# A change to a kernel

A Trainium2 kernel in Tile. Each change is traced through the code before it is run; then its result is given, and at the end why.

## The inputs

From the reference program:

~~~python
kernel_name = 'mk_adaln_ffn_d4_seqx_r4_280c99'
~~~

The reference program's inputs, by name, type and shape:

~~~text
x: float32 [32, 64, 512]
itok_B_1_198: int32 [32]
itok_B_0_7: int32 [32]
itok_B_0_6: int32 [32]
itok_Bx257_0_4111: int32 [32, 257]
itok_B_37_3939: int32 [32]
L0_cond_weights: float32 [200, 64, 64]
L0_ffn_ln1_w: float32 [512]
L0_ffn_ln2_w: float32 [512]
L0_ffn_kv_d_w: float32 [512, 128]
L0_ffn_q_d_w: float32 [512, 128]
L0_ffn_k_u_w: float32 [128, 256]
L0_ffn_v_u_w: float32 [128, 512]
L0_ffn_q_u_w: float32 [128, 256]
L0_ffn_rope_k_w: float32 [512, 256]
L0_ffn_rope_q_w: float32 [128, 256]
L0_ffn_o_w: float32 [512, 512]
L0_ffn_sh_gate: float32 [512, 256]
L0_ffn_sh_up: float32 [512, 256]
L0_ffn_sh_down: float32 [256, 512]
L0_ffn_r_gate: float32 [7, 512, 256]
L0_ffn_r_up: float32 [7, 512, 256]
L0_ffn_r_down: float32 [7, 256, 512]
L0_ffn_router_w: float32 [512, 7]
L0_ffn_router_b: float32 [7]
L1_cond_weights: float32 [8, 64, 64]
L1_ffn_gate_w: float32 [32, 512]
L1_ffn_gate_b: float32 [32]
L1_ffn_w_gate: float32 [32, 512, 256]
L1_ffn_b_gate: float32 [32, 256]
L1_ffn_w_up: float32 [32, 512, 256]
L1_ffn_b_up: float32 [32, 256]
L1_ffn_w_down: float32 [32, 256, 512]
L1_ffn_b_down: float32 [32, 512]
L2_cond_W: float32 [512, 512]
L2_cond_A: float32 [8, 16, 512]
L2_cond_Bm: float32 [8, 512, 16]
L2_cond_scalings: float32 [8]
L2_ffn_gamma: float32 [512]
L2_ffn_beta: float32 [512]
L2_ffn_mu: float32 [512, 16, 128]
L2_ffn_scale: float32 [1]
L2_ffn_W1: float32 [16, 512, 128]
L2_ffn_b1: float32 [16, 128]
L2_ffn_W2: float32 [16, 128, 512]
L2_ffn_b2: float32 [16, 512]
L3_cond_Wq: float32 [512, 512]
L3_cond_Wk: float32 [256, 512]
L3_cond_Wv: float32 [256, 512]
L3_cond_Wo: float32 [512, 512]
L3_cond_q_norm_scale: float32 [64]
L3_cond_k_norm_scale: float32 [64]
L3_cond_k_blocks: float32 [4112, 4, 16, 64]
L3_cond_v_blocks: float32 [4112, 4, 16, 64]
L3_ffn_weight: float32 [512, 512]
L3_ffn_bias: float32 [512]
~~~

## The kernel

This version passes the check below. Parts that the changes do not touch are left out, as marked.

~~~python
from contextlib import ExitStack
from functools import partial
import numpy as np
import concourse.bass as bass
import concourse.tile as tile
from concourse import mybir
F32 = mybir.dt.float32
BF16 = mybir.dt.bfloat16
F16 = mybir.dt.float16
I32 = mybir.dt.int32
U32 = mybir.dt.uint32
AF = mybir.ActivationFunctionType
ALU = mybir.AluOpType
AX = mybir.AxisListType
PSUM = bass.MemoryType.PSUM
DRAM = bass.MemoryType.DRAM
P = 128
B, T, D = 32, 64, 512
NT = B * T // P
# ... lines 20 to 24 left out
UNIT = 320
# ... lines 26 to 29 left out
KB = 21
NK = KB * BLK
CH = NK // 3
_GROUPS = ("cst", "cst01", "cst3")
def _consts():
# ... lines 35 to 51 left out
    inv = f(1.0) / f(10000.0) ** (np.arange(0, 16, 2, dtype=f) / f(16))
# ... lines 53 to 65 left out
def _rope_table():
    f = np.float32
    inv = f(1.0) / f(10000.0) ** (np.arange(32, dtype=f) / f(32))
# ... lines 69 to 73 left out
def _layout(i):
# ... lines 75 to 102 left out
    def experts(gate, up, down, *more):
        e = gate.shape[0]
        g = gate.reshape(e, 4, P, 256).transpose(0, 2, 1, 3).reshape(e * P, 1024)
# ... lines 106 to 110 left out
    a["w_r1"] = _chunks(i["L1_ffn_gate_w"].T)
# ... lines 112 to 116 left out
    a["w_2"] = _chunks(i["L2_cond_W"].T)
    a["w_a"] = _chunks(i["L2_cond_A"].reshape(P, D).T)
    a["w_b"] = i["L2_cond_Bm"].transpose(0, 2, 1).reshape(P, D)
# ... lines 120 to 123 left out
    a["mu"] = _chunks(i["L2_ffn_mu"].reshape(D, 2048))
    a["mu_s"] = i["L2_ffn_mu"].reshape(D, 2048).T
    a["w1"] = i["L2_ffn_W1"].reshape(16, 4, P, P).transpose(2, 1, 0, 3).reshape(P, 4, 2048)
    a["b1"] = i["L2_ffn_b1"].reshape(1, 2048)
    a["w2"] = i["L2_ffn_W2"].transpose(1, 0, 2)
    b2 = np.zeros((4, 32, D), np.float32)
    b2[:, 0:4] = i["L2_ffn_b2"].reshape(4, 4, D).transpose(1, 0, 2)
    a["b2"] = b2.reshape(P, D)
    wq = i["L3_cond_Wq"].reshape(2, 2, 2, 64, D).transpose(0, 2, 1, 3, 4).reshape(D, D)
    a["w_q3"] = _chunks(wq.T)
    a["w_kv3"] = _chunks(np.concatenate([i["L3_cond_Wk"], i["L3_cond_Wv"]], 0).T)
    a["w_o3"] = _chunks(i["L3_cond_Wo"].T.reshape(2, 2, 2, 64, D).transpose(0, 2, 1, 3, 4).reshape(D, D))
# ... lines 136 to 142 left out
    a["bias3"] = i["L3_ffn_bias"].reshape(1, D)
    return {k: np.ascontiguousarray(v) for k, v in a.items()}
class Prog:
    def __init__(self, tc, a, ctx):
        self.tc, self.nc, self.a = tc, tc.nc, a
        self.const = ctx.enter_context(tc.tile_pool(name="const", bufs=1))
        self.dram = ctx.enter_context(tc.tile_pool(name="scratch", bufs=1, space=DRAM))
        self.named = {}
        self.constants(self.const, "cst")
        self.flip = 0
        self.ident = self.c("ident")
        self.ones = self.c("ones")
    def constants(self, pool, group):
        t = self.load(pool, group)
        at = 0
        for name, v in _consts()[group].items():
            self.named[name] = t[:, at : at + v.shape[1]]
            at += v.shape[1]
    def c(self, name):
        return self.named[name]
    def load_x(self, pool, src, i, bufs, later=False):
        t = pool.tile([P, D], F32, name="xt", bufs=bufs)
        self.dma(t, src[i * P : (i + 1) * P, :], later=later)
        return t
    def dma(self, out, in_, eng=None, later=True):
        ins = (eng or self.nc.sync).dma_start(out=out, in_=in_)
        if later:
            self.tc.keep_in_program_order(ins)
    def results(self, pool):
        zero = pool.tile([P, D], F32, name="zero")
        self.nc.vector.memset(zero, 0.0)
        self.ys = {}
        todo = []
        for E, C, V in ((E0, C0, V0), (E1, C1, V1)):
            t = self.dram.tile([E * C + V * P, D], F32, name=f"ys{E}")
            todo += [(t, r) for r in range(E * C, E * C + V * P, 8 * P)]
            self.ys[E] = t
        def step():
            if todo:
                t, r = todo.pop(0)
                self.dma(
                    t[r : r + 8 * P, :].rearrange("(v p) d -> p v d", p=P),
# ... lines 185 to 190 stand in the diff
        self.flip ^= 1
        if self.flip:
            self.nc.scalar.copy(out, in_)
        else:
            self.nc.vector.tensor_copy(out, in_)
    def load(self, pool, name, eng=None, later=False):
        t = pool.tile(list(self.a[name].shape), F32, name=f"sb_{name}")
        self.dma(t, self.a[name], eng, later)
        return t
    def load_bcast(self, pool, name, dt=F32, parts=P, eng=None, later=False):
        n = self.a[name].shape[1]
        t = pool.tile([parts, n], dt, name=f"bc_{name}")
        self.dma(t, self.a[name][0].partition_broadcast(parts), eng, later)
        return t
# ... lines 205 to 213 left out
    def gather(self, out, src, idx, bound=None, later=False):
        kw = {} if bound is None else dict(bounds_check=bound, oob_is_err=False)
        ins = self.nc.gpsimd.indirect_dma_start(
            out=out, out_offset=None, in_=src, in_offset=bass.IndirectOffsetOnAxis(ap=idx, axis=0), **kw
        )
        if later:
            self.tc.keep_in_program_order(ins)
    def transpose4(self, ps, pool, src, name, scale=None, bufs=None, keep=None, pin=False):
        nc = self.nc
        tp = ps.tile([P, 4, P], F32, name="tp", tag="tp", **({} if bufs is None else dict(bufs=bufs)))
        for c in range(4):
            ins = nc.tensor.transpose(tp[:, c, :], src[:, c * P : (c + 1) * P], self.ident)
            if pin and c == 0:
                self.tc.keep_in_program_order(ins)
        out = pool.tile([P, 4, P], F32, name=name, **({} if keep is None else dict(bufs=keep)))
        if scale is None:
            self.evac(out, tp)
        else:
            nc.vector.tensor_tensor(out, tp, scale.unsqueeze(2).to_broadcast([P, 4, P]), ALU.mult)
        return out
# ... lines 234 to 253 left out
    def cond_weights(self, pool, src, idx, i, out=None):
        w = pool.tile([P, 64], F32, name="wsel")
        self.gather(w, self.a[src], idx[:, i : i + 1], later=out is not None)
        if out is None:
# ... lines 258 to 261 left out
def layer0(g, w3, pool3):
    tc, nc, a = g.tc, g.nc, g.a
    with ExitStack() as ctx:
        keep = ctx.enter_context(tc.tile_pool(name="l0keep", bufs=1))
        g.constants(keep, "cst01")
        clear = g.results(keep)
        xs = g.stream("x0")
        ln2 = g.load(keep, "ln2")
        m = Moe(g, ctx, keep, E0, K0, C0, V0, "w_e0", W0, l0_expert, ln2)
        with ExitStack() as c1:
# ... lines 272 to 274 left out
            x = [g.load_x(sb, a["x"], i, 5) for i in range(3)]
# ... lines 276 to 305 left out
        w3["sb"] = ctx.enter_context(tc.tile_pool(name="l3p", bufs=1))
        bridge = Bridge(g, xs)
        combined = m.run(xs, Side(g, (layer3_ahead(g, pool3, w3), bridge.work(), layer3_tables(g, w3)), w3))
        m.beyond()
        return bridge, combined
class Front:
    def __init__(self, g, sb, ps, w, br, ln2, at, m, x, xs):
        self.g, self.sb, self.ps, self.w, self.br, self.ln2 = g, sb, ps, w, br, ln2
        self.at, self.m, self.x, self.xs = at, m, x, xs
        self.held = {}
# ... lines 316 to 319 left out
    def turn(self, src, dst, act, scale=None):
        nc = self.g.nc
        tp = self.ps.tile([P, 4, P], F32, name="tp", tag="one")
        for c in range(4):
            nc.tensor.transpose(tp[:, c, :], src[:, c * P : (c + 1) * P], self.g.ident)
        if scale is not None:
            nc.vector.tensor_tensor(dst, tp, scale.unsqueeze(2).to_broadcast([P, 4, P]), ALU.mult)
        elif act:
            nc.scalar.copy(dst, tp)
        else:
            nc.vector.tensor_copy(dst, tp)
    def mix(self, i):
        g, nc, sb = self.g, self.g.nc, self.sb
# ... lines 333 to 336 left out
        o = self.ps.tile([P, D], F32, name="mix", tag="one")
# ... lines 338 to 341 left out
    def norm_turn(self, i):
        (xn,) = self.take(i, "xn")
        xnT = self.sb.tile([P, 4, P], F32, name="xnT")
        self.turn(xn, xnT, False, self.w["ln1"])
        self.keep(i, xnT=xnT)
    def latents(self, i):
        nc, w = self.g.nc, self.w
        (xnT,) = self.take(i, "xnT")
        lp = self.ps.tile([P, 2, P], F32, name="lp", tag="one")
# ... lines 351 to 358 left out
    def qkv(self, i):
        g, nc, sb, w = self.g, self.g.nc, self.sb, self.w
        xnT, lat = self.take(i, "xnT", "lat")
# ... lines 362 to 399 left out
    def scores(self, i):
        g, nc, sb = self.g, self.g.nc, self.sb
        qT, kT = self.take(i, "qT", "kT")
        s = sb.tile([P, 16, 64], F32, name="s")
        mask = g.c("causal").unsqueeze(1).to_broadcast([P, 4, 64])
        for rr in range(2):
            sp = self.ps.tile([P, 2, D], F32, name="sp", tag="big", bufs=2)
            for r2 in range(2):
                q0 = 32 * (2 * rr + r2)
                for c in range(4):
                    for b in range(2):
                        cols = slice(64 * b, 64 * b + 64)
# ... lines 412 to 460 left out
        g, nc, sb = self.g, self.g.nc, self.sb
# ... lines 462 to 475 left out
    def gate_up(self, i):
        g, nc, sb, w = self.g, self.g.nc, self.sb, self.w
# ... lines 478 to 490 left out
        for ic in range(2):
            for j in range(2):
                for c in range(4):
                    at = j * 256 + ic * P
# ... lines 495 to 543 left out
class Moe:
    def __init__(self, g, ctx, keep, E, K, C, V, wname, wlen, act, scale):
        self.g, self.keep, self.E, self.K, self.C, self.V = g, keep, E, K, C, V
        self.wname, self.wlen, self.act, self.scale = wname, wlen, act, scale
        tc = g.tc
        self.tiles = E * C // P
        self.rows = g.stream(f"rows{E}")
        self.ys = g.ys[E]
        self.slot = g.const.tile([P, NT, K], I32, name=f"slot{E}")
        self.gates = g.const.tile([P, NT, K], F32, name=f"gates{E}")
        self.vals = keep.tile([P, NT, 8], F32, name=f"vals{E}")
        self.chosen = keep.tile([P, NT, K], F32, name=f"chosen{E}")
        self.place = keep.tile([P, NT, K], F32, name=f"place{E}")
        self.idx = keep.tile([P, NT, 8], U32, name=f"idx{E}")
        self.pre = keep.tile([P, NT + 1, E], F32, name=f"pre{E}")
        self.count = keep.tile([P, E], F32, name=f"count{E}")
        self.stok = keep.tile([P, self.tiles], I32, name=f"stok{E}")
        self.wp = ctx.enter_context(tc.tile_pool(name=f"ew{E}", bufs=3, reuse_waits="tile"))
        self.wts = {}
# ... lines 563 to 570 left out
        self.bank, self.at = bank, at
# ... lines 572 to 574 left out
    def mark(self, sb, ps, tok, sl, slot, ov, i, n, tiles):
        nc, iota, K = self.g.nc, self.g.c("iota"), self.K
# ... lines 577 to 600 left out
    def put(self, sb, i, n):
        g, nc, E, K, C = self.g, self.g.nc, self.E, self.K, self.C
# ... lines 603 to 614 left out
        at = self.at[:, 0 : n * E].rearrange("p (n e) -> p n e", n=n)
# ... lines 616 to 620 left out
        slot = self.slot[:, i : i + n, :]
# ... lines 622 to 643 left out
    def beyond(self):
        g, nc, tc, E, K, V = self.g, self.g.nc, self.g.tc, self.E, self.K, self.V
# ... lines 646 to 653 left out
        with tc.If(n > 0), ExitStack() as ctx:
# ... lines 655 to 673 left out
            for i in range(NT):
# ... lines 675 to 681 left out
                at = sb.tile([P, 1, K], F32, name="vat")
# ... lines 683 to 710 left out
            for t in range(V):
# ... lines 712 to 715 left out
                xT = g.transpose4(ps, sb, xr, "vxT", self.scale)
                wg, wu, wd, bias = self.parts(wt)
# ... lines 718 to 721 left out
                nc.sync.dma_start(out=self.ys[r : r + P, :], in_=yo)
# ... lines 723 to 727 left out
    def run(self, xs, per_tile):
        g, nc, tc, E, K, C = self.g, self.g.nc, self.g.tc, self.E, self.K, self.C
        units = E * C // UNIT
        with ExitStack() as ctx:
# ... lines 732 to 734 left out
            def turn(p):
                xT = sb.tile([P, 4, 2 * UNIT], F32, name="xT", bufs=2)
                for j in range(5):
                    tp = ps.tile([P, 4, P], F32, name="tp", tag="tp")
                    for c in range(4):
                        nc.tensor.transpose(tp[:, c, :], xrs[5 * p + j][:, c * P : (c + 1) * P], g.ident)
                    out = xT[:, :, j * P : (j + 1) * P]
                    if self.scale is None:
                        g.evac(out, tp)
                    else:
                        nc.vector.tensor_tensor(
                            out, tp, self.scale.unsqueeze(2).to_broadcast([P, 4, P]), ALU.mult
                        )
                xTs[p] = xT
            def into(u):
                wg, wu, _, bias = self.parts(self.weights(u * UNIT // C))
                xT = xTs[u // 2][:, :, (u % 2) * UNIT : (u % 2 + 1) * UNIT]
                hT = sb.tile([P, 2, UNIT], F32, name="hT", bufs=3)
                for ic in range(2):
                    gu = []
                    for wj in (wg, wu):
                        o = ps.tile([P, UNIT], F32, name="gu", tag="gu", bufs=4)
                        for c in range(4):
                            nc.tensor.matmul(
                                o, wj[:, c, ic * P : (ic + 1) * P], xT[:, c, :], start=c == 0, stop=c == 3
                            )
                        gu.append(o)
                    self.act(g, sb, hT[:, ic, :], *gu, None if bias is None else bias[:, ic::2])
                hTs[u] = hT
            def out_of(t):
# ... lines 765 to 780 left out
                nc.sync.dma_start(out=self.ys[t * P : (t + 1) * P, :], in_=yo)
                per_tile(sb, ps, t)
            pairs = units // 2
            turn(0)
            for u in range(units):
# ... lines 786 to 795 left out
                if u % 2 == 1:
                    out_of(5 * p)
                    out_of(5 * p + 1)
                    if p + 1 < pairs:
                        turn(p + 1)
            for j in (2, 3, 4):
                out_of(5 * (pairs - 1) + j)
            if isinstance(per_tile, Side):
                per_tile.finish()
        def combined(pool, i, bufs, x=None):
            if x is None:
                x = g.load_x(pool, xs, i, bufs)
            for k in range(K):
                yk = pool.tile([P, D], F32, name="yk", bufs=4 if K == K1 else 6)
# ... lines 810 to 815 stand in the diff
    def __init__(self, g, xs):
        self.g, self.xs, self.ctx = g, xs, ExitStack()
        self.pool = self.ctx.enter_context(
            g.tc.tile_pool(name="bridge", bufs=1, side="right", reuse_waits="tile")
        )
        self.weights = [self.pool.tile([P, P], F32, name=f"wbd{i}") for i in range(NT)]
        self.x = []
    def work(self):
        g = self.g
        for i in range(NT):
            g.cond_weights(self.pool, "wc1", g.at1, i, self.weights[i])
            yield
        for i in range(self.AHEAD):
            self.ahead()
            yield
    def ahead(self):
        if len(self.x) < NT:
            self.x.append(self.g.load_x(self.pool, self.xs, len(self.x), self.AHEAD + 1, True))
    def close(self):
        self.ctx.close()
class Side:
    def __init__(self, g, works, w):
        self.g, self.works, self.w = g, works, w
    def __call__(self, sb, ps, t):
        self.w["ps"] = ps
        for work in self.works:
            next(work, None)
    def finish(self):
        for work in self.works:
            for _ in work:
                pass
def layer1(g, bridge, combined, beside, w2):
    tc, nc, a = g.tc, g.nc, g.a
    with ExitStack() as ctx:
        keep = ctx.enter_context(tc.tile_pool(name="l1keep", bufs=1, reuse_waits="tile"))
        g.constants(keep, "cst01")
        xin, xs = g.stream("x1in"), g.stream("x1")
        bd = g.load(keep, "b_d1")
        m = Moe(g, ctx, keep, E1, K1, C1, V1, "w_e1", W1R, l1_expert, None)
        with ExitStack() as c1:
# ... lines 856 to 860 left out
            bank, at = (ps.tile([P, 512], F32, name=k, tag=k, bufs=1) for k in ("tok", "at"))
            m.begin(sb, bank, at)
            groups = {3: 4, 7: 4, 11: 4, 13: 2, 14: 1, 15: 1}
            for i in range(NT):
                if i in (9, 12):
                    m.weights(i // 12)
                x = combined(sb, i, 3, bridge.x[i])
                bridge.ahead()
                nc.sync.dma_start(out=xin[i * P : (i + 1) * P, :], in_=x)
                o = ps.tile([P, D], F32, name="mm", tag="mm")
                nc.tensor.matmul(o, bridge.weights[i], x, start=True, stop=True)
                c = sb.tile([P, D], F32, name="c")
                nc.scalar.copy(c, o)
# ... lines 874 to 881 left out
                for last in (i - 1, i) if i == NT - 1 else (i - 1,):
                    if last in groups:
                        m.put(sb, last + 1 - groups[last], groups[last])
# ... lines 885 to 887 left out
        gates, vals = m.gates, m.vals
        nc.vector.tensor_tensor(
            gates, vals[:, :, 0:K1], vals[:, :, 0:1].to_broadcast([P, NT, K1]), ALU.subtract
        )
        nc.scalar.activation(gates, gates, AF.Exp)
        tot = keep.tile([P, NT], F32, name="tot1")
        nc.vector.tensor_reduce(tot, gates, AX.X, ALU.add)
        nc.vector.reciprocal(tot, tot)
        nc.vector.tensor_tensor(gates, gates, tot.unsqueeze(2).to_broadcast([P, NT, K1]), ALU.mult)
        def add_down_bias(sb, ps, i):
            if i >= NT:
                w2["sb"], w2["ps"] = sb, ps
                next(beside, None)
                return
            gm = sb.tile([P, K1, E1], F32, name="gm")
            for k in range(K1):
                nc.vector.tensor_scalar(
                    gm[:, k, :], g.c("iota")[:, 0:E1], m.chosen[:, i, k : k + 1], gates[:, i, k : k + 1],
# ... lines 906 to 908 left out
            nc.vector.tensor_reduce(gs, gm.rearrange("p k e -> p e k"), AX.X, ALU.add)
            gp = ps.tile([E1, P], F32, name="gp", tag="tp")
            nc.tensor.transpose(gp, gs, g.ident)
            gT = sb.tile([E1, P], F32, name="gT")
            nc.scalar.copy(gT, gp)
            o = ps.tile([P, D], F32, name="y", tag="y")
            nc.tensor.matmul(o, gT, bd, start=True, stop=True)
            x = g.load_x(sb, xin, i, 2)
            nc.vector.tensor_tensor(x, x, o, ALU.add)
            nc.sync.dma_start(out=xs[i * P : (i + 1) * P, :], in_=x)
        combined = m.run(xs, add_down_bias)
        m.beyond()
        return combined
def layer2_ahead(g, first, pool, w):
    nc, a = g.nc, g.a
    names = ("w_2", "w_a", "w_b", "mu", "w1")
    for k in names:
        w[k] = (pool if k in ("mu", "w1") else first).tile(list(a[k].shape), F32, name=f"sb_{k}", tag=f"sb_{k}")
    w["mask"] = pool.tile([P, B], F32, name="mask2")
    w["cmu"] = cmu = pool.tile([P, 16], F32, name="cmu")
    for k in names:
        for c in range(4 if k in ("mu", "w1") else 1):
            part = slice(None) if k not in ("mu", "w1") else (slice(None), slice(c, c + 1))
            g.dma(w[k][part], a[k][part])
            yield
    sb = w["sb"]
# ... lines 935 to 938 left out
    yield
    nc.vector.tensor_copy(adf, ad)
    sp = w["ps"].tile([P, 1], F32, name="sp2", tag="y")
# ... lines 942 to 944 left out
    nc.vector.tensor_scalar(w["mask"], adf, g.c("pd16"), sc, ALU.is_equal, ALU.mult)
    yield
    cs = pool.tile([P, 16], F32, name="cs2")
    for e in range(16):
        m = sb.tile([P, D], F32, name="mus", bufs=2)
        g.dma(m, a["mu_s"][e * P : (e + 1) * P, :])
        nc.scalar.activation(m, m, AF.Square, accum_out=cs[:, e : e + 1])
        yield
    cn = g.power(pool, cs, "half", "cn")
    yield
    nc.vector.tensor_scalar(cn, cn, 1e-12, None, ALU.max)
    nc.vector.reciprocal(cmu, cn)
    nc.vector.tensor_scalar(cmu, cmu, scale, None, ALU.mult)
def layer2(g, w, combined, first, w3):
    tc, nc, a = g.tc, g.nc, g.a
    with ExitStack() as ctx:
        pool = lambda name, bufs, **kw: ctx.enter_context(
            tc.tile_pool(name=name, bufs=bufs, reuse_waits="tile", **kw)
        )
        wp = pool("l2w", 1)
        sb = pool("l2sb", 1)
        s2 = pool("l2s2", 2)
        ps = pool("l2ps", 2, space=PSUM)
        xs, xb = g.stream("x2"), g.stream("x2b")
# ... lines 969 to 1178 stand in the diff
def layer3_ahead(g, pool, w):
    tc, nc, a = g.tc, g.nc, g.a
    w["kpos"] = pool.tile([P, B], F32, name="kpos")
    w["gidx"] = pool.tile([P, 3 * B], I32, name="gidx")
    w["oidx"] = pool.tile([P, 3 * B], I32, name="oidx")
    w["tab"] = g.dram.tile([P, 2, NT, 128], F32, name="tab3")
    w["wqT"] = g.dram.tile([P, 4, D], BF16, name="wqT")
    w["wsb"] = g.dram.tile([P, D], F32, name="wsb")
    sb = w["sb"]
    ps = w["ps"]
    g.constants(sb, "cst3")
    start = g.per_half(sb, "kvlen2")
    kvl = g.load_bcast(sb, "kvlen", I32)
    ki = sb.tile([B, 1], I32, name="ki")
# ... lines 1193 to 1196 left out
    yield
    w["ridx"] = ridx = sb.tile([P, NT], I32, name="ridx")
    nc.vector.tensor_scalar(ridx, start, g.c("pm64"), None, ALU.add)
    def blocks(ki, parts, n, name):
# ... lines 1201 to 1205 left out
        for k, src in enumerate((lo, ki)):
# ... lines 1207 to 1210 left out
            out.append(f)
        return out
    kl, s0, ws = blocks(kvl, P, B, "c")
    nc.vector.scalar_tensor_tensor(w["kpos"], s0, 16.0, kl, ALU.mult, ALU.subtract)
    off0 = sb.tile([P, B], F32, name="off0")
    nc.vector.scalar_tensor_tensor(off0, ws, -16.0, kl, ALU.mult, ALU.add)
    yield
    _, s0p, wsp = blocks(ki, B, 1, "p")
# ... lines 1219 to 1221 left out
    slots = sb.tile([B, KB + 5], F32, name="slots")
# ... lines 1223 to 1225 left out
    yield
    for j in range(KB + 5):
# ... lines 1228 to 1232 left out
        if j % 8 == 7:
            yield
    yield
    bp = ps.tile([KB, B], F32, name="bT", tag="tp")
    nc.tensor.transpose(bp, blk[:, 0:KB], g.ident[0:B, 0:B])
    bT = sb.tile([KB, B], F32, name="bTs")
    nc.vector.tensor_copy(bT, bp)
# ... lines 1240 to 1245 left out
    yield
    dw = sb.tile([B, B, 5], F32, name="dw")
    nc.vector.tensor_tensor(
        dw, g.ident[0:B, 0:B].unsqueeze(2).to_broadcast([B, B, 5]),
        blk[:, KB:].unsqueeze(1).to_broadcast([B, B, 5]), ALU.mult,
    )
    wp = ps.tile([P, B * 5], F32, name="wblk", tag="tp")
    nc.tensor.matmul(wp, g.ones[0:B, :], dw.rearrange("p a b -> p (a b)"), start=True, stop=True)
# ... lines 1254 to 1256 left out
    nc.vector.tensor_tensor(
        t.rearrange("p (a b) -> p a b", b=5), g.c("bj").rearrange("p (a b) -> p a b", b=5),
        off0.unsqueeze(2).to_broadcast([P, B, 5]), ALU.subtract,
# ... lines 1260 to 1264 left out
    yield
    later = []
    for at, n in ((0, P), (P, B * 5 - P)):
        tp = ps.tile([P, 2, P], F32, name="wrT", tag="tp")
        nc.tensor.transpose(tp[0:n, 0, :], wr[:, at : at + n], g.ident)
# ... lines 1270 to 1276 left out
        same = sb.tile([n, B * 5], F32, name=f"same{at}")
# ... lines 1278 to 1283 left out
    lp = ps.tile([P, B * 5], F32, name="later", tag="tp")
    for k, (ok, same) in enumerate(later):
        nc.tensor.matmul(lp, ok, same, start=k == 0, stop=k == 1)
# ... lines 1287 to 1300 left out
    nc.vector.tensor_reduce(sc, wt, AX.X, ALU.max, apply_absolute_value=True)
# ... lines 1302 to 1308 left out
    for c in range(4):
# ... lines 1310 to 1312 left out
        tp = ps.tile([P, 4, P], BF16, name="wtp", tag="tp")
# ... lines 1314 to 1316 left out
        dg = sb.tile([P, P], F32, name="dg3", bufs=2)
        nc.vector.tensor_scalar(dg, g.ident, sc[:, c : c + 1], None, ALU.mult)
        sp = ps.tile([P, P], F32, name="sp3", tag="tp")
        nc.tensor.matmul(sp, g.ones, dg, start=True, stop=True)
# ... lines 1321 to 1323 left out
def layer3_tables(g, w):
# ... lines 1325 to 1327 left out
    sb = w["sb"]
    norm = []
# ... lines 1330 to 1333 left out
    for q in range(0, NT, 4):
        cs = sb.tile([P, 4, 64], F32, name="cs3", bufs=2)
# ... lines 1336 to 1348 left out
def layer3(g, w, xs, xb):
    tc, nc, a = g.tc, g.nc, g.a
    new = g.dram.tile([N, D], F32, name="newkv")
    with ExitStack() as ctx:
        pool = lambda name, bufs, **kw: ctx.enter_context(
            tc.tile_pool(name=name, bufs=bufs, reuse_waits="tile", **kw)
# ... lines 1355 to 1357 left out
        def fetch(i):
            if i < NT:
                x[i] = g.load_x(xp, xs, i, 4, later=True)
# ... lines 1361 to 1385 left out
        with ExitStack() as c1:
# ... lines 1387 to 1395 left out
            xT, held, turned = {}, [], {}
            def turn(i):
                if i < NT:
                    xT[i] = g.transpose4(ps, sb, x[i], "xT3", bufs=3, keep=LAG + 3, pin=True)
                    fetch(i + 4)
            def heads(ps, i, q):
                tp = ps.tile([P, 4, P], F32, name="tp", tag="tp", bufs=3)
# ... lines 1403 to 1462 left out
        sb = pool("l3sb", 2)
        ps = pool("l3ps", 3, space=PSUM)
# ... lines 1465 to 1477 left out
        last = 2 * B - 1
# ... lines 1479 to 1518 left out
    def add():
        o = out.rearrange("p (h z d) -> p h z d", z=2, d=32)
        for z, op in ((0, ALU.subtract), (1, ALU.add)):
            g.tc.keep_in_program_order(
                nc.vector.tensor_tensor(o[:, :, z, :], tc_[:, :, z, :], ts[:, :, 1 - z, :], op)
            )
        return out
    return add
class Attend:
    def __init__(self, g, w, sb, ps, kvs, qT, xb):
        self.g, self.w, self.sb, self.ps, self.kvs, self.qT, self.xb = g, w, sb, ps, kvs, qT, xb
        self.kT, self.s, self.pT, self.oT, self.masks = {}, {}, {}, {}, {}
        self.products, self.rest = [], []
    def where(self, s):
        return s // 4, s // 2 % 2, s % 2
    def keys(self, s):
        g, nc = self.g, self.g.nc
        i, gp, half = self.where(s)
# ... lines 1537 to 1546 left out
    def mask(self, b):
# ... lines 1548 to 1550 left out
        mask = self.sb.tile([P, NK], F32, name="mask3", bufs=4)
        nc.vector.tensor_scalar(mask, sq, 16384.0, NEG, ALU.is_gt, ALU.mult)
        return mask
    def scores(self, s):
        nc, sb = self.g.nc, self.sb
        i, gp, half = self.where(s)
# ... lines 1557 to 1577 left out
    def turn(self, s, j):
        nc = self.g.nc
        pp = self.ps.tile([CH, 3, P], F32, name="pT", tag="tp", bufs=3)
        for c in range(3):
            nc.tensor.transpose(pp[:, c, :], self.s[s][j][:, c * CH : (c + 1) * CH], self.g.ident)
        pT = self.sb.tile([CH, 3, P], F32, name="pTs", bufs=6)
        if j == 0:
            nc.scalar.copy(pT, pp)
        else:
            nc.vector.tensor_copy(pT, pp)
        self.pT.setdefault(s, []).append(pT)
# ... lines 1589 to 1592 left out
    def values(self, s):
        nc = self.g.nc
        i, gp, half = self.where(s)
# ... lines 1596 to 1599 left out
        for c in range(3):
            for j in range(2):
                at = 256 + (2 * gp + j) * 64
# ... lines 1603 to 1614 left out
    def product(self, i, c):
        g, nc, sb, w = self.g, self.g.nc, self.sb, self.w
        if c == 0:
            self.yp = self.ps.tile([P, D], F32, name="y3", tag="y3", bufs=1)
            self.xt = g.load_x(sb, self.xb, i, 3)
        yp, x = self.yp, self.xt
        nc.tensor.matmul(yp, self.oT[i][:, c // 2, c % 2, :], w["w_o3"][:, c, :], start=c == 0, stop=c == 3)
        if c < 3:
            return
        sc = sb.tile([P, 1], F32, name="xsc")
        nc.vector.tensor_reduce(sc, yp, AX.X, ALU.max, apply_absolute_value=True)
        nc.vector.tensor_scalar(sc, sc, 1.0 / 127.0, 1e-12, ALU.mult, ALU.max)
        ri = sb.tile([P, 1], F32, name="xri")
        nc.vector.reciprocal(ri, sc)
        y = sb.tile([P, D], F32, name="y3s", bufs=1)
        yq = sb.tile([P, D], BF16, name="yq")
        round_int8(nc, y, yq, yp, ri)
        def turn():
            tp = self.ps.tile([P, 4, P], BF16, name="qtp", tag="tp", bufs=3)
            for c in range(4):
                nc.tensor.transpose(tp[:, c, :], yq[:, c * P : (c + 1) * P], w["idb"])
            self.yT = sb.tile([P, 4, P], BF16, name="yT")
            nc.scalar.copy(self.yT, tp)
        def finish():
            acc = self.ps.tile([P, D], F32, name="acc3", tag="acc", bufs=1)
            for c in range(4):
                nc.tensor.matmul(acc, self.yT[:, c, :], w["wqT"][:, c, :], start=c == 0, stop=c == 3)
            o = sb.tile([P, D], F32, name="out3")
            nc.vector.scalar_tensor_tensor(o, acc, sc, w["wsb"], ALU.mult, ALU.mult)
            nc.vector.tensor_tensor(o, o, x, ALU.add)
            nc.sync.dma_start(out=g.a["out"][i * P : (i + 1) * P, :], in_=o)
        self.rest += [lambda: None, turn, finish]
def program(tc, a):
    with ExitStack() as ctx:
        g = Prog(tc, a, ctx)
        w3 = {}
        pool3 = ctx.enter_context(tc.tile_pool(name="w3", bufs=1))
        bridge, combined = layer0(g, w3, pool3)
        first = ctx.enter_context(tc.tile_pool(name="w2a", bufs=1, reuse_waits="tile"))
        with tc.tile_pool(name="w2", bufs=1, reuse_waits="tile") as pool:
# ... lines 1655 to 1675 left out
~~~

## The check

Each version is built for the chip and then run in the instruction-level simulator with its race detector on. The run must end, and the outputs must be finite and agree with the reference within bounds. A version can fail by a data race, a semaphore race, a deadlock, NaN or inf, wrong values, a read of memory that it has not written, or a refusal by the build. The simulator fills memory that was never written with NaN and refuses most reads of bytes that still belong to an earlier tile. Tile gives a tile its slot at its first write; tiles of one tag take their slots in the order in which the code first writes them, while other ready work may be reordered; a deadlock over slots is found when the kernel is built. The race detector takes semaphore waits and drains, with what follows from them, as order. Queue order serves between TensorE's matmuls and transposes, except in the row-tile case below; on another engine it does not order a compute instruction's write after an earlier compute instruction's read, whatever the distance. It also counts as data races, when nothing orders them, two engines on one PSUM bank and 32-partition quadrant, reads included; two matmuls from different row tiles of one tiling mode into one bank and quadrant; and two Pool instructions in which different Q7 cores both read or both write the same 16 partitions, the cores being counted from each operand's start partition. A wait on an engine's compute instruction covers its earlier compute instructions. Most reads of SBUF or PSUM bytes last written under another tensor's name are refused, padding included.

## Change 1, to the kernel above

~~~diff
--- before.py
+++ after.py
@@ -185,6 +185,11 @@
                     zero.unsqueeze(1).to_broadcast([P, 8, D]),
                 )
         return step
+    def pin(self, ins):
+        self.tc.keep_in_program_order(ins)
+    def first(self, at, ins):
+        if at == 0:
+            self.pin(ins)
     def stream(self, name):
         return self.dram.tile([N, D], F32, name=name)
     def evac(self, out, in_):
@@ -810,6 +815,17 @@
                 g.gather(yk, self.ys, self.slot[:, i, k : k + 1])
                 nc.vector.scalar_tensor_tensor(x, yk, self.gates[:, i, k : k + 1], x, ALU.mult, ALU.add)
             return x
+        def fetch(pool, i, bufs):
+            x = g.load_x(pool, xs, i, bufs)
+            adds = []
+            for k in range(K):
+                yk = pool.tile([P, D], F32, name="yk", bufs=4)
+                g.gather(yk, self.ys, self.slot[:, i, k : k + 1])
+                adds.append(partial(add, x, yk, self.gates[:, i, k : k + 1]))
+            return x, adds
+        def add(x, yk, gate):
+            g.pin(nc.vector.scalar_tensor_tensor(x, yk, gate, x, ALU.mult, ALU.add))
+        combined.fetch = fetch
         return combined
 class Bridge:
     AHEAD = 4
@@ -969,210 +985,293 @@
         x = [combined(sb, 0, 3), combined(sb, 1, 3)]
         for k in ("gamma", "beta"):
             w[k] = g.load_bcast(wp, k)
-        yp = [l2_lora(g, w, sb, s2, ps, x[i], i) for i in range(2)]
+        yp = [Lora(g, w, sb, s2, ps, x[i], i).run() for i in range(2)]
         xn = l2_norm(g, w, sb, s2, yp[0])
         w["b1"] = g.load_bcast(wp, "b1", eng=nc.scalar, later=True)
         for k in ("w2", "b2"):
             w[k] = g.load(wp, k, nc.scalar, True)
         w["bias3"] = g.load_bcast(wp, "bias3", eng=nc.scalar, later=True)
+        xnT, nn = g.transpose4(ps, s2, xn[0], "xnT2"), xn[1]
+        xn = l2_norm(g, w, sb, s2, yp[1])
         last = None
-        for i in range(NT):
-            xnT, nn = g.transpose4(ps, s2, xn[0], "xnT2"), xn[1]
-            if last is None:
-                xn = l2_norm(g, w, sb, s2, yp[1])
-            def ahead():
-                if i + 1 < NT:
-                    yp = l2_lora(g, w, sb, s2, ps, x[i + 1], i + 1)
+        for i in range(NT + 1):
+            soft = Softmaxes(g, w, sb, s2, ps, xnT) if i < NT else None
+            mix = Mix(g, w, sb, s2, ps, x[i - 1], *last) if last else None
+            adds = []
+            if last and i + 1 < NT:
+                t, adds = combined.fetch(sb, i + 1, 3)
+                x.append(t)
+            if soft:
+                for q in range(4):
+                    soft.logits(q)
+                    soft.over_rows(q)
+                    if q > 0:
+                        soft.divide(q - 1)
+            if i == 0:
+                z = Mix(g, w, sb, s2, ps, None, None, None, xnT, nn, None)
+            else:
+                z = mix if mix.z is None else None
+            if z:
+                z.hidden(0)
+            if soft:
+                soft.divide(3)
+            for add in adds[0:2]:
+                add()
+            if z:
+                z.hidden(1)
+            if soft:
+                soft.highest()
+            for add in adds[2:4]:
+                add()
+            if z:
+                z.hidden(2)
+            if soft:
+                soft.over_slots()
+            if z:
+                z.hidden(3)
+            if mix:
+                lora = Lora(g, w, sb, s2, ps, x[i + 1], i + 1) if i + 1 < NT else None
+                if lora:
+                    lora.turn()
+                mix.turn(0)
+                mix.sums()
+                mix.turn(1)
+                mix.dispatch(0)
+                if lora:
+                    lora.adapter()
+                mix.turn(2)
+                if lora:
+                    norm = l2_norm_pieces(g, w, sb, s2, lora.product())
+                    next(norm)
                     if i + 2 == NT:
                         w3["w_kv3"] = first.tile([P, 4, D], F32, name="w_kv3", tag="sb_w_2")
                         g.dma(w3["w_kv3"], a["w_kv3"])
                         w3["x3"] = [first.tile([P, D], F32, name="x3", tag=f"sb_{k}") for k in ("w_a", "w_b")]
                         for j in range(2):
                             g.dma(w3["x3"][j], xs[j * P : (j + 1) * P, :])
-                    return l2_norm(g, w, sb, s2, yp)
-            lT, eT = [], []
-            for q in range(4):
-                lT.append(l2_logits(g, w, s2, ps, xnT, q))
-                eT.append(l2_over_rows(g, s2, lT[q]))
-            z = l2_hidden(g, w, sb, ps, xnT, nn) if last is None else None
-            l2_over_slots(g, sb, s2, ps, lT)
-            if last is not None:
-                xn = l2_mix(g, w, sb, s2, ps, *last, x[i - 1], xs, xb, i - 1, ahead)
-            if i + 2 < NT:
-                x.append(combined(sb, i + 2, 3))
-            last = eT, lT, xnT, nn, z
-        l2_mix(g, w, sb, s2, ps, *last, x[NT - 1], xs, xb, NT - 1, lambda: None)
+                mix.total()
+                mix.combine(0)
+                if lora:
+                    next(norm)
+                mix.dispatch(1)
+                mix.turn(3)
+                mix.project(0)
+                mix.combine(1)
+                if lora:
+                    xn = next(norm)
+                mix.dispatch(2)
+                mix.project(1)
+                mix.combine(2)
+                mix.dispatch(3)
+                mix.project(2)
+                mix.combine(3)
+            before = xnT, nn
+            if i + 1 < NT:
+                xnT, nn = g.transpose4(ps, s2, xn[0], "xnT2", pin=True), xn[1]
+            if mix:
+                mix.bias()
+                mix.project(3)
+                mix.finish(xs, xb, i - 1)
+            last = (soft.eT, soft.lT, *before, z.z if i == 0 else None) if soft else None
         return xs, xb
-def l2_lora(g, w, sb, s2, ps, x, i):
-    nc = g.nc
-    xT = g.transpose4(ps, sb, x, "fT")
-    ap = ps.tile([P, 2, T], F32, name="ap2", tag="tp")
-    for c in range(4):
-        nc.tensor.matmul(
-            ap.rearrange("p b t -> p (b t)"), w["w_a"][:, c, :], xT[:, c, :], start=c == 0, stop=c == 3
-        )
-    am = s2.tile([P, 2, T], F32, name="am")
-    nc.vector.tensor_tensor(
-        am, ap, w["mask"][:, 2 * i : 2 * i + 2].unsqueeze(2).to_broadcast([P, 2, T]), ALU.mult
-    )
-    yp = ps.tile([P, D], F32, name="yp", tag="mm")
-    for c in range(4):
-        nc.tensor.matmul(yp, xT[:, c, :], w["w_2"][:, c, :], start=c == 0, stop=False)
-    nc.tensor.matmul(yp, am.rearrange("p b t -> p (b t)"), w["w_b"], start=False, stop=True)
-    return yp
+class Lora:
+    def __init__(self, g, w, sb, s2, ps, x, i):
+        self.g, self.w, self.sb, self.s2, self.ps, self.x, self.i = g, w, sb, s2, ps, x, i
+    def turn(self):
+        g, nc = self.g, self.g.nc
+        tp = self.ps.tile([P, 4, P], F32, name="tp", tag="tp")
+        for c in range(4):
+            g.first(c, nc.tensor.transpose(tp[:, c, :], self.x[:, c * P : (c + 1) * P], g.ident))
+        self.xT = self.sb.tile([P, 4, P], F32, name="fT")
+        nc.scalar.copy(self.xT, tp)
+    def adapter(self):
+        g, nc, w, i = self.g, self.g.nc, self.w, self.i
+        ap = self.ps.tile([P, 2, T], F32, name="ap2", tag="tp")
+        for c in range(4):
+            g.first(c, nc.tensor.matmul(
+                ap.rearrange("p b t -> p (b t)"), w["w_a"][:, c, :], self.xT[:, c, :], start=c == 0, stop=c == 3
+            ))
+        self.am = self.s2.tile([P, 2, T], F32, name="am")
+        g.pin(nc.vector.tensor_tensor(
+            self.am, ap, w["mask"][:, 2 * i : 2 * i + 2].unsqueeze(2).to_broadcast([P, 2, T]), ALU.mult
+        ))
+    def product(self):
+        g, nc, w = self.g, self.g.nc, self.w
+        yp = self.ps.tile([P, D], F32, name="yp", tag="mm")
+        for c in range(4):
+            g.first(c, nc.tensor.matmul(yp, self.xT[:, c, :], w["w_2"][:, c, :], start=c == 0, stop=False))
+        nc.tensor.matmul(yp, self.am.rearrange("p b t -> p (b t)"), w["w_b"], start=False, stop=True)
+        return yp
+    def run(self):
+        self.turn()
+        self.adapter()
+        return self.product()
 def l2_norm(g, w, sb, s2, yp):
+    *_, out = l2_norm_pieces(g, w, sb, s2, yp)
+    return out
+def l2_norm_pieces(g, w, sb, s2, yp):
     nc = g.nc
     st = s2.tile([P, 6], F32, name="st")
-    nc.vector.bn_stats(st, yp)
+    g.pin(nc.vector.bn_stats(st, yp))
     mv = s2.tile([P, 2], F32, name="mv")
     nc.vector.bn_aggr(mv, st)
     ve = s2.tile([P, 1], F32, name="ve")
-    nc.vector.tensor_scalar(ve, mv[:, 1:2], 1e-5, None, ALU.add)
+    g.pin(nc.vector.tensor_scalar(ve, mv[:, 1:2], 1e-5, None, ALU.add))
     rs = g.power(s2, ve, "nhalf", "rs")
+    yield
     xl = sb.tile([P, D], F32, name="xl")
-    nc.vector.tensor_scalar(xl, yp, mv[:, 0:1], rs, ALU.subtract, ALU.mult)
+    g.pin(nc.vector.tensor_scalar(xl, yp, mv[:, 0:1], rs, ALU.subtract, ALU.mult))
     nc.gpsimd.tensor_tensor(xl, xl, w["gamma"], ALU.mult)
     nc.gpsimd.tensor_tensor(xl, xl, w["beta"], ALU.add)
     xn = sb.tile([P, D], F32, name="xn2")
     ss = s2.tile([P, 1], F32, name="ss2")
     nc.scalar.activation(xn, xl, AF.Square, accum_out=ss)
     nn = g.power(s2, ss, "half", "nn")
-    nc.vector.tensor_scalar(nn, nn, 1e-12, None, ALU.max)
+    yield
+    g.pin(nc.vector.tensor_scalar(nn, nn, 1e-12, None, ALU.max))
     rn = s2.tile([P, 1], F32, name="rn")
     nc.vector.reciprocal(rn, nn)
-    nc.vector.tensor_scalar(xn, xl, rn, None, ALU.mult)
-    return xn, nn
-def l2_hidden(g, w, sb, ps, xnT, nn):
-    nc = g.nc
-    z = []
-    for q in range(4):
+    g.pin(nc.vector.tensor_scalar(xn, xl, rn, None, ALU.mult))
+    yield xn, nn
+class Softmaxes:
+    def __init__(self, g, w, sb, s2, ps, xnT):
+        self.g, self.w, self.sb, self.s2, self.ps, self.xnT = g, w, sb, s2, ps, xnT
+        self.lT, self.eT = [], []
+    def logits(self, q):
+        g, nc, w = self.g, self.g.nc, self.w
+        lp = self.ps.tile([P, 4, P], F32, name="lp2", tag="mm")
+        for e in range(4):
+            for c in range(4):
+                g.first(e + c, nc.tensor.matmul(
+                    lp[:, e, :], w["mu"][:, c, (4 * q + e) * P : (4 * q + e + 1) * P], self.xnT[:, c, :],
+                    start=c == 0, stop=c == 3,
+                ))
+        lT = self.s2.tile([P, 4, P], F32, name="lT", bufs=8)
+        g.pin(nc.vector.tensor_tensor(
+            lT, lp, w["cmu"][:, 4 * q : 4 * q + 4].unsqueeze(2).to_broadcast([P, 4, P]), ALU.mult
+        ))
+        self.lT.append(lT)
+        if q == 1:
+            self.mx = self.sb.tile([P, 4, P], F32, name="mx")
+        if q > 0:
+            g.pin(nc.vector.tensor_tensor(self.mx, self.lT[0] if q == 1 else self.mx, lT, ALU.max))
+        if q == 3:
+            mx = self.mx
+            g.pin(nc.vector.tensor_tensor(mx[:, 0:2], mx[:, 0:2], mx[:, 2:4], ALU.max))
+            g.pin(nc.vector.tensor_tensor(mx[:, 0], mx[:, 0], mx[:, 1], ALU.max))
+    def over_rows(self, q):
+        g, nc = self.g, self.g.nc
+        l3 = self.lT[q].rearrange("p e (b t) -> p (e b) t", b=2)
+        eT = self.s2.tile([P, 4, P], F32, name="eT", bufs=6)
+        m = self.s2.tile([P, 8], F32, name="m2")
+        g.pin(nc.vector.tensor_reduce(m, l3, AX.X, ALU.max))
+        g.pin(nc.vector.tensor_tensor(
+            eT.rearrange("p e (b t) -> p (e b) t", b=2), l3, m.unsqueeze(2).to_broadcast([P, 8, T]), ALU.subtract
+        ))
+        nc.scalar.activation(eT, eT, AF.Exp)
+        self.eT.append(eT)
+    def divide(self, q):
+        g, nc = self.g, self.g.nc
+        e3 = self.eT[q].rearrange("p e (b t) -> p (e b) t", b=2)
+        inv = self.s2.tile([P, 8], F32, name="inv")
+        g.pin(nc.vector.tensor_reduce(inv, e3, AX.X, ALU.add))
+        g.pin(nc.vector.reciprocal(inv, inv))
+        nc.gpsimd.tensor_tensor(e3, e3, inv.unsqueeze(2).to_broadcast([P, 8, T]), ALU.mult)
+    def highest(self):
+        g, nc = self.g, self.g.nc
+        tp = self.ps.tile([P, P], F32, name="tp2", tag="tp")
+        g.pin(nc.tensor.transpose(tp, self.mx[:, 0], g.ident))
+        mr = self.s2.tile([P, 1], F32, name="mr")
+        g.pin(nc.vector.tensor_reduce(mr, tp, AX.X, ALU.max))
+        self.dg = self.sb.tile([P, P], F32, name="dg")
+        g.pin(nc.vector.tensor_scalar(self.dg, g.ident, mr, None, ALU.mult))
+    def over_slots(self):
+        g, nc = self.g, self.g.nc
+        bp = self.ps.tile([P, P], F32, name="bp", tag="tp")
+        g.pin(nc.tensor.matmul(bp, g.ones, self.dg, start=True, stop=True))
+        for lT in self.lT:
+            g.pin(nc.vector.tensor_tensor(lT, lT, bp.unsqueeze(1).to_broadcast([P, 4, P]), ALU.subtract))
+            g.pin(nc.scalar.activation(lT, lT, AF.Exp))
+class Mix:
+    def __init__(self, g, w, sb, s2, ps, x, eT, lT, xnT, nn, z):
+        self.g, self.w, self.sb, self.s2, self.ps, self.x = g, w, sb, s2, ps, x
+        self.eT, self.lT, self.xnT, self.nn, self.z = eT, lT, xnT, nn, z
+        self.ews, self.hs, self.gTs, self.out = {}, {}, {}, None
+    def hidden(self, q):
+        g, nc, w = self.g, self.g.nc, self.w
+        self.z = self.z or []
         cols = slice(q * D, (q + 1) * D)
-        zp = ps.tile([P, D], F32, name="zp", tag="mm")
+        zp = self.ps.tile([P, D], F32, name="zp", tag="mm")
         for c in range(4):
-            nc.tensor.matmul(zp, xnT[:, c, :], w["w1"][:, c, cols], start=c == 0, stop=c == 3)
-        t = sb.tile([P, D], F32, name=f"z{q}")
-        nc.vector.scalar_tensor_tensor(t, zp, nn, w["b1"][:, cols], ALU.mult, ALU.add)
-        z.append(t)
-    return z
-def l2_logits(g, w, s2, ps, xnT, q):
-    nc = g.nc
-    lp = ps.tile([P, 4, P], F32, name="lp2", tag="mm")
-    for e in range(4):
-        for c in range(4):
-            nc.tensor.matmul(
-                lp[:, e, :], w["mu"][:, c, (4 * q + e) * P : (4 * q + e + 1) * P], xnT[:, c, :],
-                start=c == 0, stop=c == 3,
-            )
-    lT = s2.tile([P, 4, P], F32, name="lT", bufs=8)
-    nc.vector.tensor_tensor(
-        lT, lp, w["cmu"][:, 4 * q : 4 * q + 4].unsqueeze(2).to_broadcast([P, 4, P]), ALU.mult
-    )
-    return lT
-def l2_over_rows(g, s2, lT):
-    nc = g.nc
-    l3 = lT.rearrange("p e (b t) -> p (e b) t", b=2)
-    eT = s2.tile([P, 4, P], F32, name="eT", bufs=6)
-    e3 = eT.rearrange("p e (b t) -> p (e b) t", b=2)
-    m = s2.tile([P, 8], F32, name="m2")
-    nc.vector.tensor_reduce(m, l3, AX.X, ALU.max)
-    nc.vector.tensor_tensor(e3, l3, m.unsqueeze(2).to_broadcast([P, 8, T]), ALU.subtract)
-    nc.scalar.activation(eT, eT, AF.Exp)
-    inv = s2.tile([P, 8], F32, name="inv")
-    nc.vector.tensor_reduce(inv, e3, AX.X, ALU.add)
-    nc.vector.reciprocal(inv, inv)
-    nc.gpsimd.tensor_tensor(e3, e3, inv.unsqueeze(2).to_broadcast([P, 8, T]), ALU.mult)
-    return eT
-def l2_over_slots(g, sb, s2, ps, lTs):
-    nc = g.nc
-    mx = sb.tile([P, 4, P], F32, name="mx")
-    for q in range(4):
-        nc.vector.tensor_reduce(mx[:, q], lTs[q].rearrange("p e n -> p n e"), AX.X, ALU.max)
-    nc.vector.tensor_tensor(mx[:, 0:2], mx[:, 0:2], mx[:, 2:4], ALU.max)
-    nc.vector.tensor_tensor(mx[:, 0], mx[:, 0], mx[:, 1], ALU.max)
-    tp = ps.tile([P, P], F32, name="tp2", tag="tp")
-    nc.tensor.transpose(tp, mx[:, 0], g.ident)
-    mr = s2.tile([P, 1], F32, name="mr")
-    nc.vector.tensor_reduce(mr, tp, AX.X, ALU.max)
-    dg = sb.tile([P, P], F32, name="dg")
-    nc.vector.tensor_scalar(dg, g.ident, mr, None, ALU.mult)
-    bp = ps.tile([P, P], F32, name="bp", tag="tp")
-    nc.tensor.matmul(bp, g.ones, dg, start=True, stop=True)
-    for lT in lTs:
-        nc.vector.tensor_tensor(lT, lT, bp.unsqueeze(1).to_broadcast([P, 4, P]), ALU.subtract)
-        nc.scalar.activation(lT, lT, AF.Exp)
-def l2_mix(g, w, sb, s2, ps, eT, lT, xnT, nn, z, x, xs, xb, i, between):
-    nc = g.nc
-    out = ps.tile([P, D], F32, name="out2", tag="acc", bufs=1)
-    ews, hs, gTs = [], [], []
-    z = z or l2_hidden(g, w, sb, ps, xnT, nn)
-    def turn(q):
-        ep = ps.tile([P, 4, P], F32, name="ep", tag="tp")
+            g.first(c, nc.tensor.matmul(zp, self.xnT[:, c, :], w["w1"][:, c, cols], start=c == 0, stop=c == 3))
+        t = self.sb.tile([P, D], F32, name=f"z{q}")
+        g.pin(nc.vector.scalar_tensor_tensor(t, zp, self.nn, w["b1"][:, cols], ALU.mult, ALU.add))
+        self.z.append(t)
+    def turn(self, q):
+        g, nc = self.g, self.g.nc
+        ep = self.ps.tile([P, 4, P], F32, name="ep", tag="tp")
         for e in range(4):
-            nc.tensor.transpose(ep[:, e, :], eT[q][:, e, :], g.ident)
-        ew = s2.tile([P, 4, P], F32, name="ew")
-        nc.scalar.copy(ew, ep)
-        ews.append(ew)
-    def dispatch(q):
-        hp = ps.tile([P, 2, 4, P], F32, name="hp", tag="big", bufs=1)
+            g.first(e, nc.tensor.transpose(ep[:, e, :], self.eT[q][:, e, :], g.ident))
+        self.ews[q] = self.s2.tile([P, 4, P], F32, name="ew")
+        g.pin(nc.scalar.copy(self.ews[q], ep))
+    def sums(self):
+        g, nc = self.g, self.g.nc
+        cp = self.ps.tile([P, P], F32, name="csum", tag="mm")
+        for k in range(4):
+            for j in range(4):
+                g.first(k + j, nc.tensor.matmul(
+                    cp[32 * j : 32 * j + 32, :], g.c("colsel")[:, 15 - k : 47 - k], self.lT[k][:, j, :],
+                    start=k == 0, stop=k == 3,
+                ))
+        self.cs = self.sb.tile([P, P], F32, name="csb")
+        g.pin(nc.vector.tensor_copy(self.cs, cp))
+    def dispatch(self, q):
+        g, nc = self.g, self.g.nc
+        hp = self.ps.tile([P, 2, 4, P], F32, name="hp", tag="big", bufs=1)
         for e in range(4):
             for b in range(2):
                 r = slice(64 * b, 64 * b + 64)
-                nc.tensor.matmul(
-                    hp[:, b, e, :], ews[q][r, e, :], z[q][r, e * P : (e + 1) * P], start=True, stop=True
-                )
-        h = [s2.tile([P, 4, P], F32, name="h2", bufs=3) for b in range(2)]
+                g.first(e + b, nc.tensor.matmul(
+                    hp[:, b, e, :], self.ews[q][r, e, :], self.z[q][r, e * P : (e + 1) * P], start=True, stop=True
+                ))
+        self.hs[q] = [self.s2.tile([P, 4, P], F32, name="h2", bufs=3) for b in range(2)]
         for b in range(2):
-            nc.scalar.activation(h[b], hp[:, b], AF.Gelu)
-        hs.append(h)
-    def combine(q):
-        gp = ps.tile([P, 4, P], F32, name="gp2", tag="gp", bufs=1)
+            g.pin(nc.scalar.activation(self.hs[q][b], hp[:, b], AF.Gelu))
+    def total(self):
+        g, nc = self.g, self.g.nc
+        dp = self.ps.tile([P, 1], F32, name="dp", tag="tp")
+        g.pin(nc.tensor.matmul(dp, self.cs, g.ones[:, 0:1], start=True, stop=True))
+        self.rd = self.s2.tile([P, 1], F32, name="rd")
+        g.pin(nc.vector.reciprocal(self.rd, dp))
+    def combine(self, q):
+        g, nc = self.g, self.g.nc
+        gp = self.ps.tile([P, 4, P], F32, name="gp2", tag="gp", bufs=1)
         for e in range(4):
             for b in range(2):
                 cols = slice(64 * b, 64 * b + 64)
                 for k in range(2):
                     r = slice(64 * k, 64 * k + 64)
-                    nc.tensor.matmul(
-                        gp[r, e, cols], hs[q][b][:, e, r], lT[q][:, e, cols], start=True, stop=True
-                    )
-        gT = s2.tile([P, 4, P], F32, name="gT2")
-        nc.vector.tensor_copy(gT, gp)
-        gTs.append(gT)
-    def project(q):
+                    g.first(e + b + k, nc.tensor.matmul(
+                        gp[r, e, cols], self.hs[q][b][:, e, r], self.lT[q][:, e, cols], start=True, stop=True
+                    ))
+        self.gTs[q] = self.s2.tile([P, 4, P], F32, name="gT2")
+        g.pin(nc.vector.tensor_copy(self.gTs[q], gp))
+    def project(self, q):
+        g, nc, w = self.g, self.g.nc, self.w
+        if q == 0:
+            self.out = self.ps.tile([P, D], F32, name="out2", tag="acc", bufs=1)
         for e in range(4):
-            nc.tensor.matmul(out, gTs[q][:, e, :], w["w2"][:, 4 * q + e, :], start=q + e == 0, stop=False)
-    turn(0)
-    turn(1)
-    dispatch(0)
-    cp = ps.tile([P, P], F32, name="csum", tag="mm")
-    for k in range(4):
-        for j in range(4):
-            nc.tensor.matmul(
-                cp[32 * j : 32 * j + 32, :], g.c("colsel")[:, 15 - k : 47 - k], lT[k][:, j, :],
-                start=k == 0, stop=k == 3,
-            )
-    cs = sb.tile([P, P], F32, name="csb")
-    nc.vector.tensor_copy(cs, cp)
-    ahead = between()
-    dp = ps.tile([P, 1], F32, name="dp", tag="tp")
-    nc.tensor.matmul(dp, cs, g.ones[:, 0:1], start=True, stop=True)
-    rd = s2.tile([P, 1], F32, name="rd")
-    nc.vector.reciprocal(rd, dp)
-    for q in range(4):
-        if q >= 2:
-            project(q - 2)
-        combine(q)
-        if q < 3:
-            dispatch(q + 1)
-        if q < 2:
-            turn(q + 2)
-    project(2)
-    project(3)
-    nc.tensor.matmul(out, cs, w["b2"], start=False, stop=True)
-    nc.vector.scalar_tensor_tensor(x, out, rd, x, ALU.mult, ALU.add)
-    nc.sync.dma_start(out=xs[i * P : (i + 1) * P, :], in_=x)
-    nc.gpsimd.tensor_tensor(x, x, w["bias3"], ALU.add)
-    nc.gpsimd.dma_start(out=xb[i * P : (i + 1) * P, :], in_=x)
-    return ahead
+            g.first(e, nc.tensor.matmul(
+                self.out, self.gTs[q][:, e, :], w["w2"][:, 4 * q + e, :], start=q + e == 0, stop=q + e == 6 and q == 3
+            ))
+    def bias(self):
+        self.g.pin(self.g.nc.tensor.matmul(self.out, self.cs, self.w["b2"], start=False, stop=False))
+    def finish(self, xs, xb, i):
+        g, nc, x = self.g, self.g.nc, self.x
+        g.pin(nc.vector.scalar_tensor_tensor(x, self.out, self.rd, x, ALU.mult, ALU.add))
+        nc.sync.dma_start(out=xs[i * P : (i + 1) * P, :], in_=x)
+        nc.gpsimd.tensor_tensor(x, x, self.w["bias3"], ALU.add)
+        nc.gpsimd.dma_start(out=xb[i * P : (i + 1) * P, :], in_=x)
 def round_int8(nc, tmp, out, src, scale):
     nc.vector.tensor_scalar(tmp, src, scale, MAGIC, ALU.mult, ALU.add)
     nc.vector.tensor_scalar(out, tmp, MAGIC, None, ALU.subtract)
~~~

### Trace

1. Hunks in order.
- `Prog` gains `pin` and `first`, wrappers of `keep_in_program_order`.
- `run` gains `combined.fetch`: tags `xt` and `yk`, Pool gathers, and deferred pinned adds on VectorE.
- The `layer2` loop is rewritten: `NT + 1` trips, with the softmax pieces of tile i interleaved with the mixing of tile i-1.
- `l2_lora` becomes `Lora` (tags `tp`, `mm`, tiles `fT`, `am`), and `l2_norm` becomes a generator of three yields.
- `Softmaxes` holds logits, row softmax and slot softmax (`lT` bufs=8, `eT` bufs=6, `mx`, `m2`, `inv`, `dg`; PSUM tags `mm` and `tp`).
- `Mix` holds hidden, turn, sums, dispatch, total, combine, project, bias and finish (tags `tp`, `mm`, `big`, `gp`, `acc`; tiles `ew`, `h2`, `gT2`, `csb`, `rd`, `z0` to `z3`).

2. Fetch. Does `x` have enough slots? Before the loop x[0] and x[1] are loaded. At i=1 x[2] is fetched while x[0] is mixed: three tiles, bufs 3. At i=8 x[7], x[8] and x[9] are live, again three. At i=15 and i=16 nothing is fetched. x[0] is released by its `dma_start` calls in `finish` of trip 1, and x[3] is loaded in trip 2. The adds run as `adds[0:2]` and `adds[2:4]`; `K1` is set in a left-out line, so its value is not settled here. `add` is defined after `fetch` but before any call. The `yk` bufs of 4 matches the `K == K1` branch of `combined`. Nothing fails here on the printed lines.

3. Norm generator. `*_, out = ...` takes the last yield, the pair. In the loop the three `next(norm)` calls match the three yields, and `xn` is assigned before `xn[0]` is transposed. The Pool products of `xl` use SBUF operands only, legal for that engine. At i=NT-1, `lora` is None and `xn` is not read.

4. Accumulation flags of `out2`. `start=q + e == 0` holds only at q=0, e=0. The bias matmul has `start=False, stop=False` and is issued before `project(3)`; `stop` needs q=3 with q + e == 6, so e=3. One group, one first matmul, and the Trainium skill's PSUM page says `last_mm` has no observable effect. The sum is the same set of terms, so this closes. `csum` keeps its four 32-partition outputs, each with its own start at k=0.

5. Maximum. At q=1, `mx` is written from `lT[0]` and `lT[1]`; at q=2 and q=3 it takes in the rest; then the fold over e. All bytes of `mx` are written before they are read. The exps of `lT` come in `over_slots`, after `over_rows` has read the logits. Values agree with the older form.

6. `h2` bufs=3, `ew` 2, `z` 1 each. `dispatch(0)` takes two `h2`; `dispatch(1)` comes after `combine(0)`, which frees them. `turn(0)` and `turn(1)` fill `ew`; `turn(2)` follows `dispatch(0)`, and `turn(3)` follows `dispatch(1)`. For `z`, trip 1 uses those of trip 0; trip 2 rewrites them after trip 1's dispatches. `xnT2` with two slots holds i and i-1; the transpose of i+1 at the end of a trip follows `hidden` of i-1. All of these close.

7. `eT` bufs=6. Who holds the slots when a new trip starts? Trip 0 calls `over_rows(0..3)`: four slots filled, call them s0 to s3. `last = (soft.eT, ...)` hands them to the `Mix` of trip 1, whose reader is `nc.tensor.transpose(ep[:, e, :], self.eT[q][:, e, :], g.ident)` in `turn`. Trip 1 first runs `for q in range(4)`: `soft.logits(q)`, `soft.over_rows(q)`. `over_rows(0)` takes s4, `over_rows(1)` takes s5, and `over_rows(2)` has no free slot. Its first write of `eT`, the pinned subtract, must await the release of trip 0's `eT[0]`, hence the transposes of `mix.turn(0)`.

8. Can `mix.turn(0)` run early? In the code it stands after the whole softmax part. Its first transpose is pinned through `g.first(e, ...)`. The earlier pinned TensorE work includes `logits(3)`, `highest` and `over_slots`. Does `highest` need anything after the blocked subtract? It transposes `self.mx[:, 0]`, whose last write is the fold made in `logits(3)` on VectorE. Those VectorE instructions are all pinned and stand after the pinned subtract of `over_rows(2)`. So the subtract waits on `turn(0)`, `turn(0)` stands behind the transpose of `highest`, that transpose needs the fold, and the fold stands behind the subtract.

9. Is the pin on TensorE essential? The `ep` tile of `turn(0)` has the tag `tp`, after `tp2` of `highest` and `bp` of `over_slots`. Tiles of one tag are first written in code order, so `ep` cannot be written before `tp2` even without that pin. The cycle needs only the VectorE pins and the tag order.

10. How did the older form close the same count of 6? It also made the new `eT` ahead of `l2_mix`, eight in all against six slots. But its logits and `mx` reductions were unpinned and did not depend on any `eT`. They could pass the blocked subtract, let `tp2` and `bp` go, and then `ep` could free slots: `ep` of q=0 takes the slot of `tp2`, and after its copy to `ew` the same slot serves q=1. The last logits of the trip could thus be made first. In the new form `g.pin(nc.vector.tensor_tensor(...))` on both the subtract and the `lT` product removes that freedom. The question on `eT` ends in a failure.

11. Remaining places. `lT` bufs=8 holds four old and four new, so no wait of that kind. `tp` has two slots: `tp2`, `bp`, `fT`'s turn and `ep` each have a reader that comes before the next need. The `w_kv3` and `x3` loads at i=14 reuse `w_2`, `w_a` and `w_b` after the last LoRA product, and xs rows 0 to 255 were stored in trips 1 and 2. No second fault is seen.

12. Weighing. The only fault is the slot cycle on `eT` at trip 1, independent of timing as long as `keep_in_program_order` keeps pinned instructions of an engine in order, as its name says; its body is not printed. A slot deadlock is found at build, before any run. The forecast is a deadlock.

Verdict before the run: it deadlocks (chance of passing: 8 in 100).

### Result

The version deadlocked.

~~~text
DeadlockException: Deadlock detected!
Tile xt_15998 (needed by I-15999, InstDMACopy from kernel.py::168) is waiting for a slot of tag 'xt' (without tag= or offset=, a tile's tag is its name) of pool 'l2sb' (bufs=3); all of that tag's slots are held by xt_15279, xt_15301, xt_15593.
Tile yk_16000 (needed by I-16003, InstDMACopy from kernel.py::221) is waiting for a slot of tag 'yk' (without tag= or offset=, a tile's tag is its name) of pool 'l2sb' (bufs=4); all of that tag's slots are held by yk_15595, yk_15599, yk_15603, yk_15607.
Tile eT_15685 (needed by I-15688, InstTensorTensor from kernel.py::1168) is waiting for a slot of tag 'eT' (without tag= or offset=, a tile's tag is its name) of pool 'l2s2' (bufs=6); all of that tag's slots are held by eT_15443, eT_15469, eT_15498, eT_15529, eT_15630, eT_15656.
If the tiles on a line above must be live at the same time, raise bufs= for their tag or give some of them another tag.
  line 1771, in kernel: with tile.TileContext(nc) as tc:
~~~

## Trying a fix

Steps 7 to 9 found it: eT_15685 is trip 1's third; eT_15443 to eT_15529 are trip 0's four, eT_15630 and eT_15656 trip 1's. The xt and yk lines follow from it. Hoisting `mix.turn(0)` and `mix.turn(1)` frees two slots in time, without the space of `bufs=8`.

~~~diff
--- before.py
+++ after.py
@@ -1006,4 +1006,6 @@
                     soft.logits(q)
                     soft.over_rows(q)
+                    if mix and q < 2:
+                        mix.turn(q)
                     if q > 0:
                         soft.divide(q - 1)
@@ -1034,7 +1036,8 @@
                 if lora:
                     lora.turn()
-                mix.turn(0)
+                if not soft:
+                    mix.turn(0)
+                    mix.turn(1)
                 mix.sums()
-                mix.turn(1)
                 mix.dispatch(0)
                 if lora:
~~~

Before `over_rows(2)`, two old `eT` tiles are now transposed; the other two and four new ones make six. `ew` holds exactly two until `dispatch(0)`, and each `ep` leaves `tp` by its copy before `tp2`. Trip `NT` still makes both turns. No tile is added. Counted in code order, `xt`, `yk`, `lT`, `h2` and `z` fit their slots. A fault in left-out lines or a hidden race remains the risk; a pass is likely. Chance of passing: 85 in 100.

The patched version passed the check.

The run confirms that the order fits the slots and that no second fault was hidden; the patched version was not run on a chip. The patch cures the fault: two carried tiles are freed before the third new one is needed. It gives up the place of `turn(0)` and `turn(1)` around `sums`, beside `lora.turn()`. All pins and `bufs` stay, and no other place needs mending.

## Why change 1 failed

The rule that decides the case is the stated one that tiles of one tag are first written in code order. Together with the pins on VectorE it closes the cycle; that pins keep an engine's order is read from the name `keep_in_program_order`. Before the change the logits and maxima were unpinned and could overtake the blocked `eT` subtract.

On a chip. The build stops while the instructions are being ordered, so no program exists and nothing reaches a chip.

The trace in hindsight. Steps 7 and 8 decided it, and step 9 rightly adds the `tp` order as a second link. Step 10 is wrong where it lets `bp` go along with `tp2`: in the old form the in-place subtracts on the later `lT` tiles must wait until the blocked `eT` subtracts have read them, so `bp` stays held. The slot of `tp2` alone serves both `ep` tiles, as that step then says, so its conclusion stands. Step 2 left `K1` open; the four held `yk` tiles are consistent with one fetch of four, though no printed line sets `K1`. Step 12 rested on the unprinted body of `keep_in_program_order`; the first result agrees with that reading. Step 11's finding of no second fault is borne out by the patched version's pass.

To carry over. When a change pins instructions in a software-pipelined loop, count for each tag the tiles carried from the last trip plus the new ones against `bufs`. Then check that the instruction which frees a carried tile is not ordered, by pins or by another tag's first-write order, behind the one that needs the slot.
